# A change to a kernel

A Trainium2 kernel in raw Bass. Each change is traced through the code before it is run; then its result is given, and at the end why.

## The inputs

The reference program's inputs, by name, type and shape:

~~~text
x: float32 [3125, 128]
src: int32 [50000]
dst: int32 [50000]
edge_weight: float32 [50000]
L0_gnn_W: float32 [128, 128]
L0_gnn_a: float32 [256, 1]
L1_gnn_W: float32 [3, 128, 128]
L1_gnn_b: float32 [3, 128]
L2_gnn_W: float32 [5, 256, 256]
L2_gnn_w_ih: float32 [768, 256]
L2_gnn_w_hh: float32 [768, 256]
L2_gnn_b_ih: float32 [768]
L2_gnn_b_hh: float32 [768]
L2_gnn_l0_w: float32 [256, 384]
L2_gnn_l0_b: float32 [256]
L2_gnn_l1_w: float32 [128, 256]
L2_gnn_l1_b: float32 [128]
L3_gnn_W1: float32 [128, 128]
L3_gnn_b1: float32 [128]
L3_gnn_W2: float32 [128, 128]
L3_gnn_b2: float32 [128]
~~~

## The kernel

This version passes the check below. Parts that the changes do not touch are left out, as marked.

~~~python
import concourse.bass as bass
from concourse import mybir
from concourse.alu_op_type import AluOpType as ALU
from contextlib import ExitStack
N, D, E = 3125, 128, 50000
P = 125
T = N // P
CH = 500
NQ = CH // P
NC = N // CH
SC = NC + 1
LANE = 128
# ... lines 13 to 45 left out
def gnn_kernel(nc, x, src, dst, ew, aW, aA, cW, cB, gW, wih, whh, bih, bhh, l0w, l0b, l1w, l1b,
# ... lines 47 to 63 left out
    hTD = dram("hTD", (128, 2, N))
    xhTD = dram("xhTD", (128, N))
# ... lines 66 to 68 left out
    with ctx:
# ... lines 70 to 72 left out
        PS = [banks[:, i, :] for i in range(8)]
        big = ctx.enter_context(nc.sbuf_tensor("big", [128, T * N // 2 + 1], f32))
        A = big[:].bitcast(f16)[0:P, 0:T * N].rearrange("p (t n) -> p t n", n=N)
        with ExitStack() as c:
            def sb(name, shape, dt=f32):
                return c.enter_context(nc.sbuf_tensor(name, shape, dt))
            ecol = sb("ecol", [128, 4, EG * LANE])
            edges = dict(
# ... lines 81 to 91 left out
                ident=sb("ident", [128, 128]))
# ... lines 93 to 95 left out
        layers(nc, sem, PS, big, A, x, aW, cW, cB, bih, bhh, l0b, l1b, b1, b2, out, WT, scatD, VD, whhD, l0D, l1D, w12D,
               rowD, xhD, xh1D, x1D, x2D, colD, hnD, hTD, xhTD)
def pieces(big):
    used = [0]
    def sb(name, shape, dt=f32):
        size, at = 1, used[0]
        for n in shape[1:]:
            size *= n
        used[0] += -(-size // (2 if dt == f16 else 1))
        assert used[0] <= T * N // 2, name
        v = big[0:shape[0], at:used[0]]
        if dt != f32:
            v = v.bitcast(dt)
        dims = " ".join(f"d{i}" for i in range(1, len(shape)))
        kw = {f"d{i}": shape[i] for i in range(2, len(shape))}
        return v[:, 0:size].rearrange(f"p ({dims}) -> p {dims}", **kw) if len(shape) > 2 else v[:, 0:size]
# ... lines 112 to 117 left out
def prepare(nc, sem, PS, big, edges, x, src, dst, ew, aW, aA, gW, wih, whh, l0w, l1w, w1, w2,
            keyD, csD, VD, whhD, l0D, l1D, w12D, xhD):
    with ExitStack() as c:
        sb = pieces(big)
        ecol, wcol, wp, rank, visits, tcol, scol, ident = (
            edges[n] for n in ("ecol", "wcol", "wp", "rank", "visits", "tcol", "scol", "ident"))
# ... lines 124 to 151 left out
        sq = sb("sq", [P, T, D])
        pair = sb("pair", [P, T, 2, D], f16)
        st = sb("st", [P, 4, T])
# ... lines 155 to 167 left out
        loaded, eloaded, padded, made, chain = (sem(s) for s in ("loaded", "eloaded", "padded", "made", "chain"))
        edge_t, edge_c, w_t, w_c, v_t, v_c, v_st = (
            sem(s) for s in ("edge_t", "edge_c", "w_t", "w_c", "v_t", "v_c", "v_st"))
        x_in, u_t, root_r, red_r, outs, cs_out, gathered, gath_t, gath_c = (
            sem(s) for s in ("x_in", "u_t", "root_r", "red_r", "outs", "cs_out", "gathered", "gath_t", "gath_c"))
        dve_did = sem("dve_did")
        ABC, EDGES, CS, CAND, ROWS, LESS, VAR, PAIR = range(1, 9)
        def runs(nat, rows, cols, tr, per=4):
            r = []
            for b in range(cols):
                for a in range(0, rows, per):
                    r.append((nat, tr, b, a, min(per, rows - a)))
# ... lines 180 to 187 left out
        with nc.Block() as block:
            @block.gpsimd
            def _(pool):
# ... lines 191 to 193 left out
                nc.gpsimd.memset(eps[:], EPS).then_inc(made, 1)
                nc.gpsimd.iota(base[:], [[WIN, NW]], base=0, channel_multiplier=0,
                               allow_small_or_imprecise_dtypes=True).then_inc(made, 1)
                nc.gpsimd.iota(tile_no[:], [[LANE, EG]], base=0, channel_multiplier=1,
                               allow_small_or_imprecise_dtypes=True).then_inc(made, 1)
                nc.gpsimd.iota(near4[:], [[-4, 32]], base=0, channel_multiplier=1,
                               allow_small_or_imprecise_dtypes=True).then_inc(made, 1)
                nc.gpsimd.iota(woff[:], [[32 * WC, SB]], base=0, channel_multiplier=WC // 4,
                               allow_small_or_imprecise_dtypes=True).then_inc(made, 1)
                nc.gpsimd.iota(rank[:], [[0, 1]], base=(127 + 100) << 23, channel_multiplier=-(1 << 23)).then_inc(made, 1)
                nc.gpsimd.iota(wno[:], [[1, NW]], base=1, channel_multiplier=0,
                               allow_small_or_imprecise_dtypes=True).then_inc(made, 1)
                nc.gpsimd.memset(ident[:], 0.0).then_inc(made, 1)
                pool.wait_ge(made, 8)
                nc.gpsimd.affine_select(out=ident[:], in_=ident[:], compare_op=ALU.not_equal, fill=1.0,
                                        base=0, pattern=[[-1, 128]], channel_multiplier=1).then_inc(made, 1)
# ... lines 210 to 219 left out
            def _(sp):
                sp.wait_ge(padded, 3)
                for n, (arr, to) in enumerate(((src, ei[:, 0]), (dst, ei[:, 1]), (ew, we))):
# ... lines 223 to 239 left out
            def _(pe):
                pe.wait_ge(made, 9)
# ... lines 242 to 249 left out
                for nat, tr, b, a, m in jobs:
                    ps = bank()
                    for q in range(m):
                        last = nc.tensor.transpose(ps[:, q * 128:(q + 1) * 128], nat[:, a + q, b * 128:(b + 1) * 128], ident[:])
# ... lines 254 to 261 left out
                for g in range(EG):
                    if g:
                        pe.wait_ge(edge_c, g)
                    for q, a in enumerate((cs[:, g, 0], cs[:, g, 1], key[:, g], we[:, g])):
                        last = nc.tensor.transpose(PS[6][:, q * 128:(q + 1) * 128], a, ident[:])
                    last.then_inc(edge_t, 1)
                pe.wait_ge(u_t, 1)
                for l in range(GL):
                    for kt in range(2):
                        for h in range(2):
                            i = (l * 2 + kt) * 2 + h
                            if i >= 4:
                                pe.wait_ge(v_c, i - 3)
                            for mt in range(2):
                                last = nc.tensor.matmul(PS[1 + i % 4][:, 0:HALF],
                                                        gWT[:, mt, l * S2 + kt * 128:l * S2 + (kt + 1) * 128],
# ... lines 278 to 280 left out
                for b in range(SB):
# ... lines 282 to 285 left out
                    for q in range(2):
                        last = nc.tensor.transpose(PS[6 + b % 2][:, q * 128:(q + 1) * 128], gath[:, b, q], ident[:])
                    last.then_inc(gath_t, 1)
            @block.scalar
            def _(act):
# ... lines 291 to 300 left out
                for i, (nat, tr, b, a, m) in enumerate(jobs):
                    act.wait_ge(w_t, i + 1)
                    nc.scalar.copy(tr[:, b, a * 128:(a + m) * 128], PS[i % 6][:, 0:m * 128]).then_inc(w_c, 1)
                act.wait_ge(dve_did, VAR)
                act.wait_ge(made, 1)
                nc.scalar.activation(st[:, 1, :], st[:, 0, :], ACT.Sqrt, bias=eps[0:P, :], scale=1.0 / D).then_inc(root_r, 1)
                for i in range(4 * GL):
# ... lines 308 to 311 left out
                    nc.scalar.copy(V[:, l % 2, (j // 2) * GATES + (j % 2) * HALF:(j // 2) * GATES + (j % 2 + 1) * HALF],
# ... lines 313 to 320 left out
            def _(dve):
                n = [0]
                def done(ins):
                    n[0] += 1
                    ins.then_inc(chain, 1)
                    dve.wait_ge(chain, n[0])
# ... lines 327 to 344 left out
                dve.wait_ge(made, 9)
# ... lines 346 to 403 left out
                done(V_.tensor_reduce(st[:, 2, :], xn[:], X, ALU.add))
                done(V_.tensor_scalar(st[:, 3, :], st[:, 2, :], 1.0 / D, None, ALU.mult))
                done(V_.tensor_tensor(xn[:], xn[:], bc(st[:, 3, :]), ALU.subtract))
                done(V_.tensor_tensor(sq[:], xn[:], xn[:], ALU.mult))
                V_.tensor_reduce(st[:, 0, :], sq[:], X, ALU.add).then_inc(dve_did, 1)
                dve.wait_ge(root_r, 1)
                done(V_.reciprocal(st[:, 2, :], st[:, 1, :]))
                done(V_.tensor_scalar(st[:, 0, :], st[:, 0, :], 1.0 / D, EPS, ALU.mult, ALU.add))
                newton(V_, done, st[:, 2, :], st[:, 0, :], st[:, 1, :])
                done(V_.tensor_tensor(xn[:], xn[:], bc(st[:, 2, :]), ALU.mult))
                done(V_.tensor_scalar(sq[:], xn[:], 0.0, None, ALU.max))
                done(V_.tensor_scalar(xn[:], sq[:], UP, None, ALU.mult))
# ... lines 416 to 420 left out
                for h, to in enumerate((scol, tcol)):
                    done(V_.tensor_tensor(xn[:], sq[:], uT[:, h:h + 1, :].to_broadcast([P, T, D]), ALU.mult))
# ... lines 423 to 427 left out
def counts(nc, sem, PS, banks, A, edges, keyD, scatD, WT, colD, rowD):
    with ExitStack() as c:
        def sb(name, shape, dt=f32):
            return c.enter_context(nc.sbuf_tensor(name, shape, dt))
        comb, sib, keyc, wc, wp, rank, wcol, visits, tcol, scol, ident = (
            edges[n] for n in ("comb", "sib", "keyc", "wc", "wp", "rank", "wcol", "visits", "tcol", "scol", "ident"))
# ... lines 434 to 454 left out
        root = sb("root", [P, 3, T])
# ... lines 456 to 459 left out
        names = ("set", "oh_made", "win_r", "win_out", "x_made", "x_prod", "x_added", "k0", "k1", "gap_r", "eq_r",
                 "eq_used", "tp_r", "nz_r", "acc_r", "acc_x", "root_r", "outs", "chain",
                 "kcol_r", "zeros", "tick", "dve_did", "pe_did")
        (set_, oh_made, win_r, win_out, x_made, x_prod, x_added, k0, k1, gap_r, eq_r,
         eq_used, tp_r, nz_r, acc_r, acc_x, root_r,
         outs, chain, kcol_r, zeros, tick, dve_did, pe_did) = (sem("w_" + n) for n in names)
# ... lines 466 to 495 left out
        with nc.Block() as block:
# ... lines 497 to 535 left out
            def _(dve):
# ... lines 537 to 548 left out
                def more(w, n):
                    v0, v1 = span(dve, w)
                    off = dve.value_load(visits[0:1, 2, bass.ds(w, 1)], min_val=0, max_val=ET + SPAN + int(RAISE))
                    with dve.Fori(v0, v1) as v:
                        t = nc.s_assert_within(v + off - int(RAISE), 0, EG * LANE - 1, skip_runtime_bounds_check_because=
                                               "the table of visits keeps to the edge tiles")
# ... lines 555 to 558 left out
                        dve.sem_inc(tick, 1)
# ... lines 560 to 564 left out
                def done(ins):
                    n[0] += 1
                    ins.then_inc(chain, 1)
                    dve.wait_ge(chain, n[0])
# ... lines 569 to 585 left out
                for b in range(SC):
                    dve.wait_ge(pe_did, 1 + b + 1)
                    k = W[b] // P
                    V_.tensor_reduce(top[:, 0, b * NQ:b * NQ + k], PS[b][0:P, 0:W[b]].rearrange("p (k q) -> p k q", k=k), X, ALU.min).then_inc(acc_x, 1)
# ... lines 590 to 597 left out
                done(V_.tensor_scalar(root[:, 0, :], PS[7][0:P, 0:T], 1.0, None, ALU.add))
                V_.tensor_copy(root[:, 1, :], root[:, 0, :]).then_inc(dve_did, 1)
                dve.wait_ge(root_r, 1)
                done(V_.reciprocal(root[:, 2, :], root[:, 1, :]))
                newton(V_, done, root[:, 2, :], root[:, 0, :], root[:, 1, :])
                V_.tensor_scalar(col[:, 3, :], root[:, 2, :], UP, None, ALU.mult)
                V_.tensor_copy(col[:, 2, :], root[:, 2, :]).then_inc(dve_did, 1)
# ... lines 605 to 607 left out
            def _(act):
                act.wait_ge(set_, NSET + 1)
                act.sem_inc(win_out, 4)
                act.sem_inc(nz_r, SC)
                act.sem_inc(gap_r, 2)
                def window(w, n, j):
                    act.wait_ge(win_r, w + 3)
                    nc.scalar.copy(A[:, :, bass.ds(w * WIN, n)], PS[j][0:P, 0:n * T].rearrange("p (n a) -> p a n", a=T)).then_inc(win_out, 1)
                def merge(i, h):
                    b = 2 * i + h
                    nc.scalar.copy(kcol[:, h, :], keyc[:, bass.ds(b * BATCH, BATCH)]).then_inc(kcol_r, 1)
                    act.wait_ge(k_in[h], 16 * i + 16)
                    act.wait_ge(kcol_r, b + 1)
                    act.sem_inc(tick, 1)
# ... lines 622 to 635 left out
                nc.scalar.activation(root[:, 1, :], root[:, 1, :], ACT.Sqrt).then_inc(root_r, 1)
            @block.tensor
            def _(pe):
                pe.sem_inc(win_r, 2)
                pe.sem_inc(eq_used, 2)
# ... lines 641 to 663 left out
                with pe.Fori(0, T) as j:
                    for b in range(SC):
                        pe.wait_ge(nz_r, SC * j + b + 1)
                        for q in range(W[b] // P):
                            a = b * NQ + q
# ... lines 669 to 672 left out
                pe.sem_inc(pe_did, 1)
                pe.wait_ge(acc_r, SC * T + SC)
                for b in range(SC):
                    for k in range(W[b] // P):
                        last = nc.tensor.transpose(PS[b][0:P, k * P:(k + 1) * P], acc[:, b * CH + k * P:b * CH + (k + 1) * P], ident[0:P, 0:P])
                    last.then_inc(pe_did, 1)
                pe.wait_ge(dve_did, TOPS)
                for h in range(2):
                    last = nc.tensor.transpose(PS[0][0:T, h * 128:h * 128 + P], top[:, h, :], ident[0:P, 0:P])
                last.then_inc(pe_did, 1)
class Done:
    def __init__(self, eng, sem):
        self.eng, self.sem, self.n = eng, sem, 0
    def __call__(self, ins, start=None):
        self.n += 1
        ins.then_inc(self.sem, 1)
        self.eng.wait_ge(self.sem, self.n if start is None else start + self.n)
def scatter(nc, pool, sems, scat, scatD, WT, first, end):
    got, added, landed = sems
    with pool.Fori(first, end) as b:
        pool.dma_start(scat[:], scatD[bass.ds(b, 1)].rearrange("o p c -> (o p) c")).then_inc(got, 16)
        pool.wait_ge(got, 16 * b + 16)
        pool.sem_inc(landed, 1)
        for q in range(BATCH):
# ... lines 697 to 700 left out
            pool.sem_inc(landed, 1)
def layers(nc, sem, PS, big, A, x, aW, cW, cB, bih, bhh, l0b, l1b, b1, b2, out, WT, scatD, VD, whhD, l0D, l1D, w12D,
           rowD, xhD, xh1D, x1D, x2D, colD, hnD, hTD, xhTD):
    with ExitStack() as c:
        def sb(name, shape, dt=f32):
            return c.enter_context(nc.sbuf_tensor(name, shape, dt))
        ident = sb("identf", [128, 128])
# ... lines 708 to 711 left out
        attention(nc, sem, PS, x, aW, rowD, xhD, xh1D, x1D, colD, A, ident, identh, col)
        convolutions(nc, sem, PS, cW, cB, scat, scat_sems, scatD, WT, xh1D, x1D, x2D, hnD, hTD, xhTD, A, ident, identh, col)
        gru(nc, sem, PS, bih, bhh, scat, scat_sems, scatD, WT, VD, whhD, hnD, hTD, A, ident)
    tail(nc, sem, PS, big, l0b, l1b, b1, b2, out, WT, l0D, l1D, w12D, x2D, hTD, xhTD)
def norm(V_, done, mid, y, xc, sq, st, relu_to):
    q = y.shape[1]
    bc = lambda a: a[:, :, None].to_broadcast([P, q, D])
    done(V_.tensor_reduce(st[:, 0, :], y, X, ALU.add))
    done(V_.tensor_scalar(st[:, 1, :], st[:, 0, :], 1.0 / D, None, ALU.mult))
    done(V_.tensor_tensor(xc, y, bc(st[:, 1, :]), ALU.subtract))
    done(V_.tensor_tensor(sq, xc, xc, ALU.mult))
    done(V_.tensor_reduce(st[:, 0, :], sq, X, ALU.add))
    mid(V_.tensor_scalar(st[:, 2, :], st[:, 0, :], 1.0 / D, EPS, ALU.mult, ALU.add))
    done(V_.reciprocal(st[:, 0, :], st[:, 3, :]))
    newton(V_, done, st[:, 0, :], st[:, 2, :], st[:, 3, :])
    if relu_to is None:
        done(V_.tensor_tensor(xc, xc, bc(st[:, 0, :]), ALU.mult))
    else:
        done(V_.tensor_tensor(xc, xc, bc(st[:, 0, :]), ALU.mult))
        done(V_.tensor_scalar(relu_to, xc, 0.0, None, ALU.max))
def attention(nc, sem, PS, x, aW, rowD, xhD, xh1D, x1D, colD, A, ident, identh, col):
    with ExitStack() as c:
        def sb(name, shape, dt=f32):
            return c.enter_context(nc.sbuf_tensor(name, shape, dt))
# ... lines 736 to 741 left out
        hT = sb("hT", [128, CH])
        xin = sb("xin", [P, NQ, D])
        ya = sb("ya", [P, NQ, D])
        yb = sb("yb", [P, NQ, D])
        st = sb("sta", [P, 4, NQ])
        W = sb("aWs", [128, D])
        ones = sb("ones", [P, 128], f16)
        names = ("made", "loaded", "sr_in", "sr_free", "a_r", "z_r", "e_r", "p_r", "ph_r", "pl_r", "cell_r", "tr_r",
                 "sum_r", "hT_r", "out_r", "exp_r", "var_r", "root_r", "x_in", "x_out", "y_r", "chain", "sum_free")
        (made, loaded, sr_in, sr_free, a_r, z_r, e_r, p_r, ph_r, pl_r, cell_r, tr_r,
         sum_r, hT_r, out_r, exp_r, var_r, root_r, x_in, x_out, y_r, chain, sum_free) = (sem("a0_" + n) for n in names)
# ... lines 753 to 757 left out
        def cells(eng, ch, stages, lag):
            def step(g, i, first, upto=None):
                for n, stage in enumerate(stages):
# ... lines 761 to 772 left out
        with nc.Block() as block:
            @block.sync
            def _(sp):
# ... lines 776 to 778 left out
                def body(ch, w):
# ... lines 780 to 784 left out
                    sp.dma_start(xin[:, 0:k, :], xt[:, bass.ds(ch * NQ, k), :]).then_inc(x_in, 16)
                    sp.wait_ge(y_r, 2 * ch + 1)
                    sp.dma_start(x1D[:, bass.ds(ch * NQ, k), :], ya[:, 0:k, :]).then_inc(x_out, 16)
                    sp.wait_ge(y_r, 2 * ch + 2)
                    sp.dma_start(xh1D[:, bass.ds(ch * NQ, k), :], yb[:, 0:k, :]).then_inc(x_out, 16)
                sp.sem_inc(x_in, 16)
                sp.sem_inc(x_out, 32)
# ... lines 792 to 794 left out
            def _(pool):
                nc.gpsimd.memset(ones[:], 1.0).then_inc(made, 1)
                nc.gpsimd.memset(ident[:], 0.0).then_inc(made, 1)
                nc.gpsimd.memset(identh[:], 0.0).then_inc(made, 1)
                pool.wait_ge(made, 3)
                for m in (ident, identh):
                    nc.gpsimd.affine_select(out=m[:], in_=m[:], compare_op=ALU.not_equal, fill=1.0,
                                            base=0, pattern=[[-1, 128]], channel_multiplier=1).then_inc(made, 1)
                pool.sem_inc(pl_r, UN)
# ... lines 804 to 810 left out
            def _(act):
                act.wait_ge(loaded, 48)
                def body(ch, w):
# ... lines 814 to 821 left out
                    def high(m, j, i, g):
                        act.wait_ge(p_r, m + 1 + 2 * UN)
                        act.wait_ge(cell_r, m - 1 + 2 * UN)
                        nc.scalar.copy(ph[:, i % 3, 0, 0:w], z[:, i, 0:w]).then_inc(ph_r, 1)
                    cells(act, ch, [lift, expo, high], 2)
                    act.sem_inc(sr_free, 1)
                    act.wait_ge(out_r, ch + 1)
                    nc.scalar.activation(yb[:, 0:k, :].rearrange("p k d -> p (k d)"), PS[5][0:P, 0:k * D], ACT.Exp).then_inc(exp_r, 1)
                    act.wait_ge(var_r, ch + 1)
                    nc.scalar.activation(st[:, 3, 0:k], st[:, 2, 0:k], ACT.Sqrt).then_inc(root_r, 1)
                chunks(act, body)
            @block.tensor
            def _(pe):
                pe.wait_ge(made, 5)
                pe.wait_ge(loaded, 48)
                pe.sem_inc(cell_r, 2 * UN)
                def body(ch, w):
                    k = w // P
                    pe.wait_ge(sum_free, ch + 1)
                    def turn(m, j, i, g):
                        pe.wait_ge(p_r, m - 1 + 2 * UN)
                        for q in range(k):
                            last = nc.tensor.matmul(PS[2 + i % 3][0:P, q * P:(q + 1) * P],
                                                    A[:, bass.ds(ch * NQ + q, 1), bass.ds(j * P, P)].rearrange("p o n -> p (o n)"),
                                                    identh[0:P, 0:P], start=True, stop=True)
                        last.then_inc(tr_r, 1)
# ... lines 848 to 861 left out
                    cells(pe, ch, [turn, wait_turn, cell], 2)
                    pe.wait_ge(hT_r, ch + 1)
                    for q in range(k):
                        last = nc.tensor.matmul(PS[5][0:P, q * D:(q + 1) * D], hT[:, q * P:(q + 1) * P], W[:], start=True, stop=True)
# ... lines 866 to 868 left out
            def _(dve):
                V_ = nc.vector
                dve.wait_ge(loaded, 48)
                dve.sem_inc(sr_free, 2)
                dve.sem_inc(p_r, 2 * UN)
                dve.sem_inc(sum_free, 1)
                def body(ch, w):
# ... lines 876 to 885 left out
                    dve.sem_inc(sr_free, 1)
                    dve.wait_ge(cell_r, ch * T + T + 2 * UN)
                    K_ = 17
                    n0 = done.n
                    def dn(ins):
                        done.n += 1
                        ins.then_inc(chain, 1)
                        dve.wait_ge(chain, ch * K_ + done.n - n0)
                    dn(V_.tensor_scalar(inv[:, 0:w], PS[1][:, 0:w], 1e-8, None, ALU.max))
                    dn(V_.reciprocal(inv[:, 0:w], inv[:, 0:w]))
                    V_.scalar_tensor_tensor(hT[:, 0:w], PS[0][:, 0:w], 1.0 / UP, inv[:, 0:w], ALU.mult, ALU.mult).then_inc(hT_r, 1)
                    dve.wait_ge(hT_r, ch + 1)
                    dve.sem_inc(sum_free, 1)
# ... lines 899 to 901 left out
                    dn(V_.tensor_scalar(t, t, 1.0, -1.0, ALU.min, ALU.add))
                    dn(V_.scalar_tensor_tensor(t, o, 0.0, t, ALU.max, ALU.add))
                    dve.wait_ge(x_in, 16 * ch + 32)
                    dn(V_.tensor_tensor(y, t, xin[:, 0:k, :], ALU.add))
                    dve.sem_inc(y_r, 1)
                    def mid(ins):
                        ins.then_inc(var_r, 1)
                        dve.wait_ge(root_r, ch + 1)
                    norm(V_, dn, mid, y, t, xin[:, 0:k, :], st[:, :, 0:k], t)
                    dve.sem_inc(y_r, 1)
                    dve.wait_ge(x_out, 32 * ch + 64)
                    assert done.n - n0 == K_, done.n - n0
                done = Done(dve, chain)
                chunks(dve, body)
def convolutions(nc, sem, PS, cW, cB, scat, scat_sems, scatD, WT, xh1D, x1D, x2D, hnD, hTD, xhTD, A, ident, identh, col):
    with ExitStack() as c:
        def sb(name, shape, dt=f32):
            return c.enter_context(nc.sbuf_tensor(name, shape, dt))
# ... lines 920 to 928 left out
        ya = sb("y1a", [P, NQ, D])
        yb = sb("y1b", [P, NQ, D])
        yc = sb("y1c", [P, NQ, D])
        st = sb("st1", [P, 4, NQ])
        hs = sb("hs1", [128, 2, CH])
        zt = sb("zt1", [128, 1, P])
        names = ("loaded", "g_r", "agg_r", "aT_r", "o_r", "var_r", "root_r", "chain", "y_free", "x1_in", "x2_r",
                 "x2_out", "pair_r", "pair_out", "tr_r", "hs_r", "hs_out0", "hs_out1", "zset", "z_out", "var2", "root2", "chain2")
        (loaded, g_r, agg_r, aT_r, o_r, var_r, root_r, chain, y_free, x1_in, x2_r,
# ... lines 938 to 955 left out
        with nc.Block() as block:
# ... lines 957 to 961 left out
            def _(sp):
# ... lines 963 to 966 left out
                sp.dma_start(hTD[:, 1, :].rearrange("p (t n) -> p t n", n=P), zt[:].to_broadcast([128, T, P])).then_inc(z_out, 16)
                sp.wait_ge(agg_r, (CL - 1) * SC)
                sp.dma_start(x2, x1D).then_inc(x1_in, 16)
                for s_, n in ((hs_out0, 32), (hs_out1, 32)):
                    sp.sem_inc(s_, n)
                def body(ch, w):
                    tiles = bass.ds(ch * NQ, w // P)
                    sp.wait_ge(x2_r, ch + 1)
                    sp.dma_start(x2D[:, tiles, :], x2[:, tiles, :]).then_inc(x2_out, 16)
                    sp.wait_ge(pair_r, ch + 1)
                    sp.dma_start(hnD[:, tiles, :, 0:D], pair[:, tiles]).then_inc(pair_out, 16)
                def after(ch, w, par, c):
                    sp.wait_ge(hs_r, ch + 3)
                    for to in (hTD[:, 0, bass.ds(ch * CH, w)], xhTD[:, bass.ds(ch * CH, w)]):
# ... lines 981 to 986 left out
            def _(pe):
                pe.wait_ge(loaded, 48)
                pe.sem_inc(o_r, 1)
                def step(l, ch, w, s):
# ... lines 991 to 998 left out
                    for q in range(k):
                        for part in range(2):
                            last = nc.tensor.matmul(PS[0][:, q * P:(q + 1) * P],
                                                    G[:, half, bass.ds(ch * NQ + q, 1), part, :].rearrange("p o a d -> p (o a d)"),
# ... lines 1003 to 1011 left out
                pe.sem_inc(tr_r, 1)
                def after(ch, w, par, c):
                    pe.wait_ge(pair_r, ch + 1)
                    pe.wait_ge(hs_r, ch + 1)
                    for q in range(w // P):
                        last_ = nc.tensor.transpose(PS[2 + par][:, q * P:(q + 1) * P], yb[:, q, :], ident[0:P, 0:P])
# ... lines 1018 to 1020 left out
            def _(act):
                def step(l, ch, w, s):
# ... lines 1023 to 1026 left out
                    act.wait_ge(var_r, s + 1)
                    nc.scalar.activation(st[:, 3, 0:k], st[:, 2, 0:k], ACT.Sqrt).then_inc(root_r, 1)
                steps(act, step)
                act.sem_inc(hs_r, 2)
                def body(ch, w):
                    step(CL - 1, ch, w, (CL - 1) * SC + ch)
                    act.wait_ge(var2, ch + 1)
                    nc.scalar.activation(st[:, 3, 0:w // P], st[:, 2, 0:w // P], ACT.Sqrt).then_inc(root2, 1)
                def after(ch, w, par, c):
                    act.wait_ge(tr_r, ch + 2)
                    act.wait_ge(hs_out[par], 32 * c + 32)
                    nc.scalar.copy(hs[:, par, 0:w], PS[2 + par][:, 0:w]).then_inc(hs_r, 1)
                last(act, body, after)
            @block.vector
            def _(dve):
                V_ = nc.vector
                dve.wait_ge(loaded, 48)
                dve.sem_inc(y_free, 1)
# ... lines 1045 to 1049 left out
                dve.sem_inc(g_r, SC)
                done = Done(dve, chain)
                def conv(dn, l, ch, w, s):
                    k = w // P
                    tiles = bass.ds(ch * NQ, k)
                    y, xc, sq = ya[:, 0:k, :], yb[:, 0:k, :], yc[:, 0:k, :]
                    dve.wait_ge(o_r, s + 2)
                    dn(V_.tensor_tensor(y, PS[1][0:P, 0:k * D].rearrange("p (k d) -> p k d", d=D),
                                        col[:, 2, tiles][:, :, None].to_broadcast([P, k, D]), ALU.mult))
                    dve.sem_inc(y_free, 1)
                    dn(V_.tensor_tensor(y, y, bias[:, bass.ds(l, 1), :].to_broadcast([P, k, D]), ALU.add))
                    dn(V_.tensor_scalar(y, y, 0.0, None, ALU.max))
                    def mid(ins):
                        ins.then_inc(var_r, 1)
                        dve.wait_ge(root_r, s + 1)
                    norm(V_, dn, mid, y, xc, sq, st[:, :, 0:k], None)
                    dn(V_.tensor_tensor(xr[:, tiles, :], xr[:, tiles, :], xc, ALU.add))
                def counted(step, start, chain_, each):
                    n = [0]
                    def dn(ins):
                        n[0] += 1
                        ins.then_inc(chain_, 1)
                        dve.wait_ge(chain_, start + step * each + n[0])
                    return dn, n
                def step(l, ch, w, s):
                    k = w // P
                    dn, n = counted(s, 0, chain, K_)
                    tiles = bass.ds(ch * NQ, k)
                    y = ya[:, 0:k, :]
                    conv(dn, l, ch, w, s)
                    dn(V_.tensor_tensor(y, xr[:, tiles, :], col[:, 3, tiles][:, :, None].to_broadcast([P, k, D]), ALU.mult))
                    nxt = bass.ds((l + 1) % 2, 1)
                    dn(V_.tensor_copy(G[:, nxt, tiles, 0, :].rearrange("p o k d -> p (o k) d"), y))
                    V_.tensor_tensor(G[:, nxt, tiles, 1, :].rearrange("p o k d -> p (o k) d"), y,
                                     G[:, nxt, tiles, 0, :].rearrange("p o k d -> p (o k) d"), ALU.subtract).then_inc(g_r, 1)
                    dve.wait_ge(g_r, s + 1 + SC)
                    assert n[0] == K_, n[0]
                K_, KL = 17, 31
                steps(dve, step)
                def body(ch, w):
                    k = w // P
                    dn, n = counted(ch, dn2.n, chain2, KL)
                    tiles = bass.ds(ch * NQ, k)
                    y, sq, h, x2t = ya[:, 0:k, :], yc[:, 0:k, :], yb[:, 0:k, :], x2[:, tiles, :]
                    dve.wait_ge(tr_r, ch + 1)
                    conv(dn, CL - 1, ch, w, (CL - 1) * SC + ch)
                    dve.wait_ge(x1_in, 16)
                    dn(V_.tensor_tensor(x2t, x2t, xr[:, tiles, :], ALU.add))
                    dve.sem_inc(x2_r, 1)
                    def mid(ins):
                        ins.then_inc(var2, 1)
                        dve.wait_ge(root2, ch + 1)
                    norm(V_, dn, mid, x2t, y, sq, st[:, :, 0:k], h)
                    dn(V_.tensor_scalar(y, h, UP, None, ALU.mult))
                    dn(V_.tensor_copy(pair[:, tiles, 0, :], y))
                    dn(V_.tensor_tensor(pair[:, tiles, 1, :], y, pair[:, tiles, 0, :], ALU.subtract))
                    dve.sem_inc(pair_r, 1)
                    assert n[0] == KL, n[0]
                last(dve, body, lambda *a: None)
def gru(nc, sem, PS, bih, bhh, scat, scat_sems, scatD, WT, VD, whhD, hnD, hTD, A, ident):
    with ExitStack() as c:
        def sb(name, shape, dt=f32):
            return c.enter_context(nc.sbuf_tensor(name, shape, dt))
# ... lines 1113 to 1119 left out
        stg = sb("stg2", [P, NQ, 2, 128], f16)
# ... lines 1121 to 1127 left out
        KEPT = (NC - 1) * NQ
        assert NC % 2 == 0
        def run(eng, sums, gates, late, copy=lambda *a: None, end=lambda l: None):
            def layer(l, halves):
                s = l * SC
                sums(l, 0, CH, s, halves, 0)
                copy(l, 0, CH, s, halves, 0)
                sums(l, 1, CH, s + 1, halves, 1)
                gates(l, 0, CH, s, halves, 0)
                copy(l, 1, CH, s + 1, halves, 1)
                with eng.Fori(1, NC // 2) as c:
                    for q in range(2):
# ... lines 1140 to 1143 left out
                        copy(l, ch, CH, s + ch, halves, q)
# ... lines 1145 to 1147 left out
                copy(l, NC, P, s + NC, halves, 0)
# ... lines 1149 to 1160 left out
        with nc.Block() as block:
# ... lines 1162 to 1165 left out
            def _(sp):
                for t in (slice(0, KEPT), slice(KEPT, T)):
# ... lines 1168 to 1172 left out
                def store(l, ch, k, s, hf):
# ... lines 1174 to 1176 left out
                    sp.dma_start(hnD[:, bass.ds(ch * NQ, k), :, hf * 128:(hf + 1) * 128], stg[:, 0:k]).then_inc(st_out, 16)
                def state(ch, s):
                    sp.wait_ge(hn_r, 2 * s + 1)
                    sp.sem_inc(tick, 1)
                    sp.wait_ge(z_g, 2 * s + 3)
                    sp.wait_ge(hn_out, 32 * s + 32)
                    sp.dma_start(H[:], hTD[:, :, bass.ds(ch * CH, CH)]).then_inc(H_in, 16)
                def sums(l, ch, w, s, halves, par):
                    if not (isinstance(ch, int) and ch == 0):
                        state(ch - 1, s - 1)
                    if w != CH:
                        sp.dma_start(HL[:], hTD[:, :, NC * CH:N]).then_inc(HL_in, 16)
                        sp.wait_ge(agg_r, s + 1)
                        sp.wait_ge(st_out, 16 * stored(l, NC - 2, 0) + 16)
                        sp.dma_start(G[:, 0:KEPT - NQ], hnD[:, 0:KEPT - NQ]).then_inc(G_in, 16)
                def gates(l, ch, w, s, halves, par):
                    for hf in range(2):
                        sp.wait_ge(hn_r, 2 * s + hf + 2)
                        sp.dma_start(hTD[:, hf, bass.ds(ch * CH, w)], HN[:, hf, 0:w]).then_inc(hn_out, 16)
                    store(l, ch, w // P, s, 0)
                def late(l, ch, w, s):
                    store(l, ch, w // P, s, 1)
                    if isinstance(ch, int) and ch == NC - 2:
                        sp.wait_ge(st_out, 16 * stored(l, NC - 1, 0) + 16)
                        sp.dma_start(G[:, KEPT - NQ:KEPT], hnD[:, KEPT - NQ:KEPT]).then_inc(G_in, 16)
# ... lines 1202 to 1205 left out
                sp.sem_inc(st_out, 16)
                sp.sem_inc(hn_out, 32)
# ... lines 1208 to 1212 left out
            def _(pe):
                pe.sem_inc(z_g, 3)
                pe.sem_inc(tr_r, 1)
                pe.wait_ge(loaded, 48)
                def turn(e, hf, k):
                    pe.wait_ge(hn_r, e + 2)
                    pe.wait_ge(lo_r, e + 2)
                    for q in range(k):
                        last = nc.tensor.transpose(PS[6][0:P, q * 128:(q + 1) * 128], HN[:, hf, q * P:(q + 1) * P], ident[:])
                    last.then_inc(tr_r, 1)
# ... lines 1223 to 1239 left out
                def gates(l, ch, w, s, halves, par):
# ... lines 1241 to 1247 left out
                    for hf in range(2):
                        m = 2 * s + hf
                        def gate(bank, free, ready, g, terms):
                            pe.wait_ge(free, m + 1)
                            terms = [(wt, a, kt) for wt, a in terms for kt in range(halves)]
                            for n, (wt, a, kt) in enumerate(terms):
                                last = nc.tensor.matmul(PS[bank][:, 0:w], wt[:, kt, g:g + 128], a[:, kt, 0:w],
# ... lines 1255 to 1260 left out
                    turn(2 * s, 0, w // P)
                def late(l, ch, w, s):
                    turn(2 * s + 1, 1, w // P)
                run(pe, sums, gates, late)
            @block.scalar
            def _(act):
                act.wait_ge(bs_r, 1)
                act.sem_inc(r_r, 1)
                def high(l, ch, w, s, hf):
                    e, k = 2 * s + hf, w // P
                    act.wait_ge(tr_r, e + 2)
                    if direct(ch):
                        act.wait_ge(agg_r, l * SC + SC)
                        to = G[:, ch * NQ:ch * NQ + k, 0, hf * 128:(hf + 1) * 128]
# ... lines 1275 to 1279 left out
                def copy(l, ch, w, s, halves, par):
                    first = isinstance(ch, int) and ch == 0
                    if first and halves == 2:
                        late(l - 1, NC, P, s - 1)
                    act.wait_ge(agg_r, s + 1)
                    act.wait_ge(z_g, 2 * s + 3)
                    for half in range(halves):
                        nc.scalar.activation(aT[:, half, 0:w], SUMS[par][half][:, 0:w], ACT.Copy, scale=1.0 / UP).then_inc(aT_r, 2 // halves)
# ... lines 1288 to 1301 left out
                act.sem_inc(aT_r, 2)
                run(act, lambda *a: None, gates, late, copy)
            @block.vector
            def _(dve):
# ... lines 1306 to 1308 left out
                for s_, n in ((u1, 1), (dz_r, 1), (hn_r, 1), (lo_r, 2)):
                    dve.sem_inc(s_, n)
                def low(l, ch, w, s, hf):
                    e, k = 2 * s + hf, w // P
                    dve.wait_ge(hi_r, e + 1)
                    if direct(ch):
                        high, to = (G[:, ch * NQ:ch * NQ + k, part, hf * 128:(hf + 1) * 128] for part in range(2))
# ... lines 1316 to 1328 left out
                    for hf in range(2):
                        m = 2 * s + hf
                        dve.wait_ge(r_r, m + 2)
                        dve.wait_ge(h_g, m + 1)
                        n, d = HN[:, hf, 0:w], PS[4][:, 0:w]
                        V_.scalar_tensor_tensor(n, PS[3][:, 0:w], bh[:, 4 + hf:5 + hf], n, ALU.add, ALU.mult).then_inc(u1, 1)
                        dve.wait_ge(u1, m + 2)
                        dve.wait_ge(i_g, m + 1)
                        V_.tensor_tensor(n, n, PS[4][:, 0:w], ALU.add).then_inc(u2, 1)
                        dve.wait_ge(u2, m + 1)
                        dve.wait_ge(z_r, m + 1)
                        V_.tensor_tensor(d, PS[5][:, 0:w], h[:, hf, 0:w], ALU.mult).then_inc(d_r, 1)
                        dve.wait_ge(n_r, m + 1)
                        V_.scalar_tensor_tensor(n, PS[5][:, 0:w], -1.0, n, ALU.add, ALU.mult).then_inc(dz_r, 1)
                        dve.wait_ge(d_r, m + 1)
                        dve.wait_ge(dz_r, m + 2)
                        V_.tensor_tensor(n, d, n, ALU.subtract).then_inc(hn_r, 1)
                    low(l, ch, w, s, 0)
                def late(l, ch, w, s):
                    low(l, ch, w, s, 1)
                run(dve, sums, gates, late)
def tail(nc, sem, PS, big, l0b, l1b, b1, b2, out, WT, l0D, l1D, w12D, x2D, hTD, xhTD):
    with ExitStack() as c:
# ... lines 1352 to 1359 stand in the diff
        st = sb("st3", [P, 4, T])
        x3T = sb("x3T", [128, N])
        y0 = sb("y0", [128, 2, CH])
        y1 = sb("y1", [128, CH])
        a = sb("a3", [128, 2, CH])
        b = sb("b3", [128, 2, CH])
        o = sb("o3", [P, 2, NQ, D])
        L0, L1, W = sb("L0", [128, 3, 256]), sb("L1", [128, 2, 128]), sb("W3", [128, 2, D])
        bl0, bl1 = sb("bl0", [128, 2]), sb("bl1", [128, 1])
        bb = sb("bb", [P, 2, D])
        ident = sb("ident3", [128, 128])
        names = ("made", "loaded", "h_in", "m0", "a0", "m1", "a1", "tr", "x_r", "var_r", "root_r", "chain", "xh_r", "t2", "t2c",
                 "agg", "a_r", "b_r", "o_g", "o_r", "out0", "out1", "bias_r", "w_used", "o1", "o2")
        (made, loaded, h_in, m0, a0, m1, a1, tr, x_r, var_r, root_r, chain, xh_r, t2, t2c,
         agg, a_r, b_r, o_g, o_r, out0, out1, bias_r, w_used, o1, o2) = (sem("t_" + n) for n in names)
        w_in = [sem(f"t_w{i}") for i in range(RING)]
        outs = (out0, out1)
        wid = lambda ch: min(CH, N - ch * CH)
        ot = out.rearrange("(k p) d -> p k d", p=P)
        with nc.Block() as block:
            @block.gpsimd
            def _(pool):
                nc.gpsimd.memset(ident[:], 0.0).then_inc(made, 1)
                pool.wait_ge(made, 1)
                nc.gpsimd.affine_select(out=ident[:], in_=ident[:], compare_op=ALU.not_equal, fill=1.0,
                                        base=0, pattern=[[-1, 128]], channel_multiplier=1).then_inc(made, 1)
            @block.sync
            def _(sp):
                for to, frm in ((L0, l0D), (L1, l1D), (W, w12D)):
                    sp.dma_start(to[:].rearrange("p a b -> p (a b)"), frm).then_inc(loaded, 16)
                sp.dma_start(bl0[:], l0b.rearrange("(c p) -> p c", p=128), allow_slow_non_contiguous=True).then_inc(loaded, 16)
                sp.dma_start(bl1[:], l1b.rearrange("(c p) -> p c", p=128), allow_slow_non_contiguous=True).then_inc(loaded, 16)
                for n, v in enumerate((b1, b2)):
                    sp.dma_start(bb[:, n, :], v.rearrange("(o d) -> o d", o=1).to_broadcast([P, D])).then_inc(loaded, 16)
# ... lines 1394 to 1403 stand in the diff
                    sp.dma_start(ot[:, ch * NQ:ch * NQ + k, :], o[:, ch % 2, 0:k, :]).then_inc(outs[ch % 2], 16)
                sp.wait_ge(out0, 16 * (SC - SC // 2))
                sp.wait_ge(out1, 16 * (SC // 2))
            @block.scalar
            def _(act):
# ... lines 1409 to 1417 stand in the diff
                    if ch:
                        act.wait_ge(m1, ch)
# ... lines 1420 to 1435 stand in the diff
                        load(g, i)
            @block.tensor
# ... lines 1438 to 1450 stand in the diff
                    if ch:
                        pe.wait_ge(a1, ch)
                    for kt in range(2):
                        last = nc.tensor.matmul(PS[2][:, 0:w], L1[:, kt, :], y0[:, kt, 0:w], start=(kt == 0), stop=(kt == 1))
                    last.then_inc(m1, 1)
                    pe.wait_ge(a1, ch + 1)
                    if ch:
                        pe.wait_ge(x_r, ch)
# ... lines 1459 to 1480 stand in the diff
                for ch in range(SC):
                    k = wid(ch) // P
                    pe.wait_ge(a_r, ch + 1)
                    pe.wait_ge(b_r, ch + 1)
                    for q in range(k):
                        for n, v in enumerate((a, b)):
                            last = nc.tensor.matmul(PS[ch][0:P, q * D:(q + 1) * D], v[:, ch % 2, q * P:(q + 1) * P], W[:, n, :], start=(n == 0), stop=(n == 1))
                    last.then_inc(o_g, 1)
            @block.vector
            def _(dve):
                V_ = nc.vector
                dn = Done(dve, chain)
                dve.wait_ge(loaded, 16 * 8)
                dn(V_.tensor_tensor(bb[:, 0, :], bb[:, 0, :], bb[:, 1, :], ALU.add))
                for ch in range(SC):
                    k = wid(ch) // P
# ... lines 1497 to 1508 stand in the diff
                    k = wid(ch) // P
                    dve.wait_ge(o_g, ch + 1)
                    if ch >= 2:
                        dve.wait_ge(outs[ch % 2], 16 * (ch // 2))
                    v = o[:, ch % 2, 0:k, :]
                    V_.tensor_tensor(v, PS[ch][0:P, 0:k * D].rearrange("p (k d) -> p k d", d=D), bb[:, 0:1, :].to_broadcast([P, k, D]), ALU.add).then_inc(o1, 1)
                    dve.wait_ge(o1, ch + 1)
                    V_.scalar_tensor_tensor(v, v, ALPHA, v, ALU.mult, ALU.max).then_inc(o2, 1)
                    dve.wait_ge(o2, ch + 1)
                    V_.tensor_tensor(v, v, x3[:, ch * NQ:ch * NQ + k, :], ALU.add).then_inc(o_r, 1)
                for ch in range(SC):
                    w = wid(ch)
                    if ch >= 2:
                        dve.wait_ge(o_g, ch - 1)
                    t = x3T[:, ch * CH:ch * CH + w]
                    V_.tensor_tensor(a[:, ch % 2, 0:w], PS[ch][:, 0:w], t, ALU.add).then_inc(a_r, 1)
                    V_.tensor_tensor(b[:, ch % 2, 0:w], PS[ch][:, 0:w], t, ALU.mult).then_inc(b_r, 1)
                    if ch:
                        finish(ch - 1)
                finish(SC - 1)
_INS = ['x', 'src', 'dst', 'edge_weight', 'L0_gnn_W', 'L0_gnn_a', 'L1_gnn_W', 'L1_gnn_b', 'L2_gnn_W',
        'L2_gnn_w_ih', 'L2_gnn_w_hh', 'L2_gnn_b_ih', 'L2_gnn_b_hh', 'L2_gnn_l0_w', 'L2_gnn_l0_b',
        'L2_gnn_l1_w', 'L2_gnn_l1_b', 'L3_gnn_W1', 'L3_gnn_b1', 'L3_gnn_W2', 'L3_gnn_b2']
# ... lines 1532 to 1546 left out
~~~

## The check

Each version is built for the chip and then run in the instruction-level simulator with its race detector on. The run must end, and the outputs must be finite and agree with the reference within bounds. A version can fail by a data race, a semaphore race, a deadlock, NaN or inf, wrong values, a read of memory that it has not written, or a refusal by the build. The simulator fills memory that was never written with NaN and refuses most reads of bytes that still belong to an earlier tile. The race detector takes semaphore waits and drains, with what follows from them, as order. Queue order serves between TensorE's matmuls and transposes, except in the row-tile case below; on another engine it does not order a compute instruction's write after an earlier compute instruction's read, whatever the distance. It also counts as data races, when nothing orders them, two engines on one PSUM bank and 32-partition quadrant, reads included; two matmuls from different row tiles of one tiling mode into one bank and quadrant; and two Pool instructions in which different Q7 cores both read or both write the same 16 partitions, the cores being counted from each operand's start partition. A wait on an engine's compute instruction covers its earlier compute instructions. Most reads of SBUF or PSUM bytes last written under another tensor's name are refused, padding included.

## Change 1, to the kernel above

~~~diff
--- before.py
+++ after.py
@@ -1352,8 +1352,8 @@
         sb = pieces(big)
         RING = 5
         wt = sb("wt", [128, RING, N])
-        hT = sb("hT3", [128, 2, CH])
-        xT = sb("xT3", [128, CH])
+        hT = sb("hT3", [128, 2, 2, CH])
+        xT = sb("xT3", [128, 2, CH])
         x3 = sb("x3", [P, T, D])
         xc = sb("xc3", [P, T, D])
         sq = sb("sq3", [P, T, D])
@@ -1394,10 +1394,10 @@
                 sp.dma_start(x3[:], x2D).then_inc(loaded, 16)
                 for ch in range(SC):
                     w = wid(ch)
-                    if ch:
-                        sp.wait_ge(m0, ch)
-                    sp.dma_start(hT[:, :, 0:w], hTD[:, :, ch * CH:ch * CH + w]).then_inc(h_in, 16)
-                    sp.dma_start(xT[:, 0:w], xhTD[:, ch * CH:ch * CH + w]).then_inc(h_in, 16)
+                    if ch >= 2:
+                        sp.wait_ge(m0, ch - 1)
+                    sp.dma_start(hT[:, ch % 2, :, 0:w], hTD[:, :, ch * CH:ch * CH + w]).then_inc(h_in, 16)
+                    sp.dma_start(xT[:, ch % 2, 0:w], xhTD[:, ch * CH:ch * CH + w]).then_inc(h_in, 16)
                 for ch in range(SC):
                     sp.wait_ge(o_r, ch + 1)
                     k = wid(ch) // P
@@ -1409,9 +1409,15 @@
                 rows = WT.rearrange("n o -> (n o)")
                 def load(g, i):
                     act.dma_start(wt[:, i, :], rows[bass.ds((g * RING + i) * P * N, 128 * N)].rearrange("(p n) -> p n", n=N)).then_inc(w_in[i], 16)
-                for i in range(RING):
-                    load(0, i)
                 act.wait_ge(loaded, 16 * 8)
+                def root(ch):
+                    act.wait_ge(var_r, ch + 1)
+                    tiles = slice(ch * NQ, ch * NQ + wid(ch) // P)
+                    nc.scalar.activation(st[:, 3, tiles], st[:, 2, tiles], ACT.Sqrt).then_inc(root_r, 1)
+                def copy(ch):
+                    w = wid(ch)
+                    act.wait_ge(t2, ch + 1)
+                    nc.scalar.copy(x3T[:, ch * CH:ch * CH + w], PS[6 + ch % 2][:, 0:w]).then_inc(t2c, 1)
                 for ch in range(SC):
                     w = wid(ch)
                     act.wait_ge(m0, ch + 1)
@@ -1420,16 +1426,18 @@
                     for h in range(2):
                         last = nc.scalar.activation(y0[:, h, 0:w], PS[h][:, 0:w], ACT.Relu, bias=bl0[:, h:h + 1])
                     last.then_inc(a0, 1)
+                    if ch:
+                        root(ch - 1)
                     act.wait_ge(m1, ch + 1)
                     if ch:
                         act.wait_ge(tr, ch)
                     nc.scalar.activation(y1[:, 0:w], PS[2][:, 0:w], ACT.Relu, bias=bl1[:, 0:1]).then_inc(a1, 1)
-                act.wait_ge(var_r, 1)
-                nc.scalar.activation(st[:, 3, :], st[:, 2, :], ACT.Sqrt).then_inc(root_r, 1)
-                for ch in range(SC):
-                    w = wid(ch)
-                    act.wait_ge(t2, ch + 1)
-                    nc.scalar.copy(x3T[:, ch * CH:ch * CH + w], PS[6 + ch % 2][:, 0:w]).then_inc(t2c, 1)
+                    if ch:
+                        copy(ch - 1)
+                    if ch < RING:
+                        load(0, ch)
+                root(SC - 1)
+                copy(SC - 1)
                 with act.Fori(1, T // RING) as g:
                     for i in range(RING):
                         act.wait_ge(w_used, g * RING + i - (RING - 1))
@@ -1438,13 +1446,20 @@
             def _(pe):
                 pe.wait_ge(made, 2)
                 pe.wait_ge(loaded, 16 * 8)
+                def turn(ch):
+                    pe.wait_ge(xh_r, ch + 1)
+                    if ch >= 2:
+                        pe.wait_ge(t2c, ch - 1)
+                    for q in range(wid(ch) // P):
+                        last = nc.tensor.transpose(PS[6 + ch % 2][:, q * P:(q + 1) * P], xc[:, ch * NQ + q, :], ident[0:P, 0:P])
+                    last.then_inc(t2, 1)
                 for ch in range(SC):
                     w = wid(ch)
                     pe.wait_ge(h_in, 32 * ch + 32)
                     if ch:
                         pe.wait_ge(a0, ch)
                     for h in range(2):
-                        for kt, v in enumerate((hT[:, 0, 0:w], hT[:, 1, 0:w], xT[:, 0:w])):
+                        for kt, v in enumerate((hT[:, ch % 2, 0, 0:w], hT[:, ch % 2, 1, 0:w], xT[:, ch % 2, 0:w])):
                             last = nc.tensor.matmul(PS[h][:, 0:w], L0[:, kt, h * 128:(h + 1) * 128], v, start=(kt == 0), stop=(kt == 2))
                     last.then_inc(m0, 1)
                     pe.wait_ge(a0, ch + 1)
@@ -1459,22 +1474,16 @@
                     for q in range(w // P):
                         last = nc.tensor.transpose(PS[3][0:P, q * 128:(q + 1) * 128], y1[:, q * P:(q + 1) * P], ident[:])
                     last.then_inc(tr, 1)
-                pe.wait_ge(xh_r, 1)
-                for ch in range(SC):
-                    w = wid(ch)
-                    if ch >= 2:
-                        pe.wait_ge(t2c, ch - 1)
-                    for q in range(w // P):
-                        last = nc.tensor.transpose(PS[6 + ch % 2][:, q * P:(q + 1) * P], xc[:, ch * NQ + q, :], ident[0:P, 0:P])
-                    last.then_inc(t2, 1)
+                    if ch:
+                        turn(ch - 1)
+                turn(SC - 1)
                 pe.wait_ge(t2c, SC)
                 def tile(g, i, start=False, stop=False):
                     pe.wait_ge(w_in[i], 16 * g + 16)
                     for ch in range(SC):
                         w = wid(ch)
-                        last = nc.tensor.matmul(PS[ch][:, 0:w], xcs(g, i), wt[0:P, i, ch * CH:ch * CH + w], start=start, stop=stop)
+                        last = nc.tensor.matmul(PS[ch][:, 0:w], xc[:, g * RING + i, :], wt[0:P, i, ch * CH:ch * CH + w], start=start, stop=stop)
                     last.then_inc(w_used, 1)
-                xcs = lambda g, i: xc[:, g * RING + i, :]
                 for g in range(T // RING):
                     for i in range(RING):
                         tile(g, i, start=(g == 0 and i == 0), stop=(g == T // RING - 1 and i == RING - 1))
@@ -1497,12 +1506,13 @@
                     dve.wait_ge(tr, ch + 1)
                     v = x3[:, ch * NQ:ch * NQ + k, :]
                     V_.tensor_tensor(v, v, PS[3][0:P, 0:k * D].rearrange("p (k d) -> p k d", d=D), ALU.add).then_inc(x_r, 1)
-                dve.wait_ge(x_r, SC)
-                def mid(ins):
-                    ins.then_inc(var_r, 1)
-                    dve.wait_ge(root_r, 1)
-                norm(V_, dn, mid, x3[:], xc[:], sq[:], st, xc[:])
-                dve.sem_inc(xh_r, 1)
+                    dve.wait_ge(x_r, ch + 1)
+                    def mid(ins):
+                        ins.then_inc(var_r, 1)
+                        dve.wait_ge(root_r, ch + 1)
+                    t = slice(ch * NQ, ch * NQ + k)
+                    norm(V_, dn, mid, v, xc[:, t, :], sq[:, t, :], st[:, :, t], xc[:, t, :])
+                    dve.sem_inc(xh_r, 1)
                 dve.wait_ge(w_used, T)
                 dve.wait_ge(t2c, SC)
                 def finish(ch):
~~~

### Trace

1. Hunks in order, with no judgement.
- Buffers: `hT` becomes [128, 2, 2, CH] and `xT` becomes [128, 2, CH], both carved by `pieces(big)`.
- Sync: the load wait moves from `m0 >= ch` for `ch >= 1` to `m0 >= ch - 1` for `ch >= 2`. Destinations take slot `ch % 2`. Both DMAs still increment `h_in`.
- Scalar: the initial weight loads move into the chunk loop. `root` and `copy` become per-chunk helpers using `var_r`, `root_r`, `t2`, `t2c`.
- Tensor: `turn(ch)` into PS[6 + ch % 2] joins the chunk loop, one chunk late. The layer-0 matmuls read slot `ch % 2`. `xcs` is inlined.
- Vector: the norm runs per chunk on slices of `x3`, `xc`, `sq`, `st`; `var_r`, `root_r`, `xh_r` now count to SC.

2. Constants: N = 3125 and CH = 500 give NC = 6, SC = 7, NQ = 4, T = 25. Chunks 0 to 5 are 500 wide with k = 4; chunk 6 is 125 wide with k = 1.

3. Does the larger carving fit? `assert used[0] <= T * N // 2` allows 39062 words. In fp32 words the pieces are wt 15625, hT 2000, xT 1000, x3, xc and sq 3200 each, st 100, x3T 3125, y0 1000, y1 500, a and b 1000 each, o 1024, L0 768, L1 256, W 256, bl0 2, bl1 1, bb 256, ident 128. The sum is 37641 words, or 150564 bytes against 156248. It fits with 5684 bytes over.

4. Can SP overwrite a slot still being read? Chunk 2 goes to slot 0 after `sp.wait_ge(m0, 1)`, which chunk 0's last matmul raises. Chunk 6 goes to slot 0 after `m0 >= 5`, which covers chunk 4. TensorE matmuls complete in program order, so the last one's increment covers the earlier reads. The overwrite side is ordered.

5. Is the arrival side ordered? The lines are `sp.dma_start(hT[:, ch % 2, :, 0:w], ...).then_inc(h_in, 16)`, `sp.dma_start(xT[:, ch % 2, 0:w], ...).then_inc(h_in, 16)`, and on TensorE `pe.wait_ge(h_in, 32 * ch + 32)`.
Before the change, chunk 1's loads waited for `m0 >= 1`. That comes after TensorE passed `h_in >= 32`, so only one pair could be outstanding and the count was exact.
After it, trips 0 and 1 of the SP loop have no wait at all. Four DMAs are issued back to back: hT slot 0, xT slot 0, hT slot 1, xT slot 1. All four raise `h_in`, with a total of 64.
TensorE at ch = 0 waits for 32. Which increments can make 32? Any partial increments of the four: for example some of chunk 0's plus some of chunk 1's, with hT0 still landing.

6. Does the SP queue close this by finishing DMAs in order? The Trainium skill's DMA page says completion is not FIFO per issuing engine. Each participating SDMA engine posts its own +1, and two DMAs in flight on one semaphore let a wait pass before the earlier one has fully landed; it asks for one semaphore per in-flight slot. These are 128-partition transfers spread over engines that finish independently, so `h_in >= 32` does not name chunk 0's pair. No later line guards it: the matmul reading `hT[:, ch % 2, 0, 0:w]` follows directly, with only `a0` between for ch > 0.

7. Does the earlier `loaded` wait help? `pe.wait_ge(loaded, 16 * 8)` covers eight other DMAs: L0, L1, W, bl0, bl1, two rows of bb and x3. It orders nothing about the `h_in` pairs, which are issued later.

8. Middle trip, ch = 3: SP issues chunk 3 after `m0 >= 2`, that is, after chunk 1's matmuls. Chunk 2's pair was issued after `m0 >= 1` and may still be in flight. TensorE then waits for `h_in >= 96` for chunk 2, while chunks 2 and 3 together can carry the count from 64 to 128. The same ambiguity holds. On the last trip the wait is 224, which is the full total, so chunk 6 itself is exact.

9. Is there a deadlock in the interleaving? Trip 1: TensorE raises `m0` = 2 and waits `a0 >= 2`. ScalarE gives it, then `root(0)` waits `var_r >= 1`. VectorE reaches that after `tr >= 1`, which trip 0 of TensorE raised. ScalarE then waits `m1 >= 2`, gives `a1` = 2, and waits `t2 >= 1` in `copy(0)`. TensorE needs `a1 >= 2` and `x_r >= 1`, transposes, then `turn(0)` needs `xh_r >= 1`. VectorE gives that after `root_r >= 1`, already issued. No cycle. After the loop `root(6)` needs `tr >= 7`, raised by TensorE before `turn(6)`; this closes as well.

10. Do the PSUM banks clash? `turn(ch)` waits `t2c >= ch - 1`, so bank 6 or 7 is rewritten only after the copy of chunk ch - 2. While ScalarE copies one of the two, TensorE writes the other. The big matmuls into PS[0] to PS[6] follow `pe.wait_ge(t2c, SC)`. VectorE's last read of PS[3] precedes `xh_r` = 7, which `turn(6)` awaited. Banks are ordered.

11. Per-chunk norm: `dve.wait_ge(x_r, ch + 1)` orders the add before the reduction. `mid` raises `var_r` to ch + 1 by one instruction and waits `root_r >= ch + 1`, raised once per `root`. `xh_r` follows the last `done` wait. Slices of `st` are disjoint between chunks. The body of `newton` is left out, but it takes `done` and slices only.

12. Moved weight loads: for ch = 0 to 4 `load(0, ch)` issues on ScalarE into slot ch with its own `w_in[ch]`. The five are all issued before the `Fori` that starts at group 1. TensorE's `pe.wait_ge(w_in[i], 16)` still covers each, because every slot has its own semaphore, unlike `h_in`.

13. Weighing: space, banks, norm and the interleaving close. The `h_in` wait does not. It is present from the first trip on every schedule, because chunk 1's DMAs are issued with no dependence on TensorE passing `h_in >= 32`. The wait can be met by differing increments, which is a semaphore race. The unordered read of `hT` slot 0 is its consequence as a data race and ranks second. The forecast is a semaphore race on `h_in`.

Verdict before the run: it fails with a semaphore race (chance of passing: 5 in 100).

### Result

The version failed with a semaphore race.

~~~text
SemaphoreRace: PE (I-10175) waits for semaphore $223 t_h_in >= 32, which can be met by SP (I-9987) (incremented it to 16), SP (I-9988) (incremented it to 32) and also by SP (I-9989) (incremented it to 48), SP (I-9990) (incremented it to 64): on hardware the wait may pass after either.
~~~

## Trying a fix

Step 5 of the trace found this fault: the PE wait `t_h_in >= 32` for chunk 0 can be met by SP's I-9987 and I-9988, chunk 0's pair, or by I-9989 and I-9990, chunk 1's. The repair must let chunk 1's pair start only after chunk 0's has landed.

~~~diff
--- before.py
+++ after.py
@@ -1397,4 +1397,6 @@
                     if ch >= 2:
                         sp.wait_ge(m0, ch - 1)
+                    if ch:
+                        sp.wait_ge(h_in, 32 * ch)
                     sp.dma_start(hT[:, ch % 2, :, 0:w], hTD[:, :, ch * CH:ch * CH + w]).then_inc(h_in, 16)
                     sp.dma_start(xT[:, ch % 2, 0:w], xhTD[:, ch * CH:ch * CH + w]).then_inc(h_in, 16)
~~~

Before pair ch is issued, SP waits for `32 * ch`, the exact total of all earlier pairs. Every later increment is then ordered after those that TensorE counts. The two slots remain, and chunk ch + 1 can still land while chunk ch is multiplied. No semaphore or space is added, and SP waits only for its own issued DMAs, so no cycle arises. The remaining risk is a fault the first one hid, in the per-chunk norm or the moved transposes. Chance of passing: 90 in 100.

The patched version passed the check.

The run confirms that SP's wait `h_in >= 32 * ch` removes the race; the patched version was not run on a chip. The fault is cured, with more order than needed: pairs can no longer be in flight together, though a load can still overlap the matmuls. The cause says the repair "must let chunk 1's pair start only after chunk 0's has landed"; a semaphore per slot, with TensorE's count per slot, would also do.

## Why change 1 failed

The deciding rule is in the Trainium skill's DMA page: with two DMAs in flight on one semaphore, a wait can pass before the earlier one has fully landed. An increment that a wait did not count is safe if it is ordered after that wait or after the increments it counted.

Before the change, `if ch: sp.wait_ge(m0, ch)` gave the first order, through TensorE; the patched version gives the second. By that page a chip could read stale `hT` or `xT` bytes (not run).

The trace in hindsight. The forecast was right, by the right cause. Steps 5 and 6 decided it. Recounting gives 37641 words or 150564 bytes, 5684 spare; eight `loaded` DMAs; waits of 96 for chunk 2 and 224 for the last. The result bears out step 5 directly; step 8's later trips are the same ambiguity and are not named by the message. The patched version keeps the two slots, the per-chunk norm, the interleaved `turn`, `root` and `copy`, and the moved weight loads, which settles the doubts of steps 9 to 12 for the check. Step 11 rested on the left-out body of `newton`. The data race ranked second in step 13 goes with the same repair.

To carry over. When a load loop goes from one buffer to two slots and its free-slot wait loosens, count how many DMAs can be in flight on each semaphore; a wait below their combined total needs a semaphore per slot, or the increments it does not count must be ordered, either after that wait itself or after the increments it counts, as when the issuing engine waits for the earlier loads' full count before it issues the next.
